# A change to a kernel

A Trainium2 kernel in raw Bass. Each change is traced through the code before it is run; then its result is given, and at the end why.

## The inputs

From the reference program:

~~~python
kernel_name = 'mk_hybrid_d1_jaxref_r8_621e21'
~~~

The reference program's inputs, by name, type and shape:

~~~text
L0_attn_a_q: float32 [4, 1024, 128]
L0_attn_a_w_qs: float32 [128, 1024]
L0_attn_a_w_ks: float32 [128, 1024]
L0_attn_a_w_vs: float32 [128, 1024]
L0_attn_a_w_rel_pos_k: float32 [192, 1024]
L0_attn_a_rel_embed_bias: float32 [1, 8, 1, 128]
L0_attn_a_rel_pos_bias: float32 [1, 8, 1, 128]
L0_attn_a_w_out: float32 [1024, 128]
L0_attn_a_b_out: float32 [128]
L0_attn_b_Wq: float32 [128, 128]
L0_attn_b_bq: float32 [128]
L0_attn_b_Wk: float32 [128, 8]
L0_attn_b_bk: float32 [8]
L0_attn_b_Wv: float32 [128, 8]
L0_attn_b_bv: float32 [8]
L0_attn_b_Wo: float32 [128, 128]
L0_attn_b_bo: float32 [128]
L0_ffn_Wg: float32 [8, 128]
L0_ffn_W1: float32 [8, 512, 128]
L0_ffn_b1: float32 [8, 512]
L0_ffn_Wo: float32 [128, 256]
L0_ffn_bo: float32 [128]
~~~

## The kernel

This version passes the check below. Parts that the changes do not touch are left out, as marked.

~~~python
import math
from contextlib import ExitStack
import numpy as np
import concourse.bass as bass
from concourse import mybir
from concourse.alu_op_type import AluOpType as ALU
F32 = mybir.dt.float32
F32R = mybir.dt.float32r
U32 = mybir.dt.uint32
ACT = mybir.ActivationFunctionType
AX = mybir.AxisListType.X
B, L, D = 4, 1024, 128
NT = B * L // 128
H, DK = 8, 128
NF = 96
E, FH = 8, 256
HB, DB = 16, 8
EPS_LN = 1e-5
# ... lines 19 to 25 stand in the diff
NQ = NTI // 4
NFT, NFL = 75, 64
NDUP = 128 - NFT
NFB = NFT + NFL - NDUP
NHC = B * H
# ... lines 31 to 45 stand in the diff
    return lambda b, bank: [("ln_stats", p, b), ("ln_total", p, b), ("ln_scale", p, b, 0), ("ln_turn", p, b, 0, bank),
                            ("ln_scale", p, b, 1), ("ln_turn", p, b, 1, bank)]
def gates(g, b):
    return [(u, g, b) for u in ("gt_logits", "gt_best", "gt_place", "gt_share", "gt_combine")]
# ... lines 50 to 110 left out
def plan_f(f):
    p = []
    side = splits(2 * f + 1)(B - 1, 7) + gates(f, B - 1) + ([] if f else [("b_prepare",)])
# ... lines 114 to 126 left out
    return p + [("f_merge", f, NT - 1), ("f_fin", f, NT - 1), ("f_proj", f, NT - 1)] + side
def spread(many, few, start=0):
    r, at = list(many[:start]), 0
    rest = many[start:]
    for i, m in enumerate(rest):
        r.append(m)
        upto = len(few) * (i + 1) // len(rest)
        r += few[at:upto]
        at = upto
# ... lines 136 to 150 stand in the diff
        m = prepare(n + 1)[:AHEAD]
        k = AHEAD // 3
# ... lines 153 to 160 stand in the diff
        r, prev = [], []
        price, pw = [], 0
# ... lines 163 to 170 stand in the diff
                    prev.append(("b_norm", b, g, ch))
        return r, prev, price
    out = first(0) + prepare(0) + chain(0)
    late, tail = splits(2)(B - 1, 7) + [("xb_bias", b) for b in range(B)], []
# ... lines 175 to 184 stand in the diff
        side = spread(side, late, 9) if side else late
        late = [("b_norm2", b, g, 1)]
        if g == 3:
            late += [(u, b, half) for half in range(2) for u in ("b_out", "b_out2")]
        if g == 0 and b:
            late += splits(3)(b - 1, 7) + gates(1, b - 1)
        total, goal, done, spent = sum(price), sum(cost(u) for u in side), 0, 0
# ... lines 192 to 203 stand in the diff
    return e.matmul(out, ll, rh, start=False, stop=True)
def over(ap, *pairs):
    return bass.AP(ap.tensor, ap.offset, [ap.ap[0], *[list(q) for q in pairs]])
class Program:
    def __init__(self, nc, dram):
        self.nc, self.dr = nc, dram
        self.ctx = ExitStack()
        with self.ctx as ctx:
            self.S = {n: ctx.enter_context(nc.semaphore(n)) for n in SIGNALS}
            self.d_x = [ctx.enter_context(nc.semaphore(f"d_x{b}")) for b in range(B)]
# ... lines 214 to 227 left out
    def memory(self):
        nc = self.nc
        keep = lambda n, s, d=F32: self.ctx.enter_context(nc.sbuf_tensor(n, s, d))
        self.ps = self.ctx.enter_context(nc.psum_tensor("ps", [128, 8, 512], F32))
        self.x = keep("x", [128, NT, 128])
        self.ident, self.maskq = keep("ident", [128, 128]), keep("maskq", [128, 512])
        self.iota, self.lowmask = keep("iota", [128, E]), keep("lowmask", [128, 2])
        self.xh, self.xl = keep("p_xh", [128, B * L], F32R), keep("p_xl", [128, B * L], F32R)
# ... lines 236 to 245 left out
        with ExitStack() as c:
            sb = lambda n, s, d=F32: c.enter_context(nc.sbuf_tensor("a_" + n, s, d))
# ... lines 248 to 262 left out
            self.bias = sb("bias", [128, 2, H])
# ... lines 264 to 270 left out
        sb = lambda n, s, d=F32: self.ctx.enter_context(nc.sbuf_tensor("r_" + n, s, d))
        self.Wh, self.Wl = sb("Wh", [128, E, 512], F32R), sb("Wl", [128, E, 512], F32R)
        self.oh, self.ol = sb("oh", [128, 2, 128], F32R), sb("ol", [128, 2, 128], F32R)
        self.fbo = sb("bo", [128, 128])
        self.y, self.yk = sb("y", [128, 2, 512]), sb("yk", [128, 2, 512])
        self.sig = self.y[:, :, :].rearrange("p a (c n) -> p (a c) n", c=2)
        self.gt = self.yk[:, :, :].rearrange("p a (c n) -> p (a c) n", c=2)
        self.acc, self.acc2 = sb("acc", [128, 2, FH]), sb("acc2", [128, 2, FH])
        self.ost = self.acc[:, 0, :].rearrange("p (k d) -> p k d", k=2)
        self.th, self.tl = sb("th", [128, 2, FH], F32R), sb("tl", [128, 2, FH], F32R)
        self.bwh, self.bwl = sb("wh", [128, 6, 128], F32R), sb("wl", [128, 6, 128], F32R)
# ... lines 282 to 294 stand in the diff
        with ExitStack() as c:
            self.w1st, self.w1r = (c.enter_context(nc.sbuf_tensor(n, [128, E, 512], F32)) for n in ("wst", "wr"))
        self.Q = sb("Q", [128, 2, 4, L], F32R)
    def sync(self, e):
        S, dr = self.S, self.dr
        xin = dr["q"].rearrange("(n p) d -> p n d", p=128)
        def weight_loads(h):
            hs = slice(128 * h, 128 * h + 128)
# ... lines 303 to 306 left out
        def bottom_row(out, name, sem, cs):
            v = dr[name][:, cs]
            e.dma_start(out[0:127, :], bass.AP(v.tensor, v.offset, [[0, 127], [1, cs.stop - cs.start]])).then_inc(sem, 16)
# ... lines 310 to 312 left out
        e.dma_start(self.bias[:, :, :], dr["bias_a"].rearrange("d (a h) -> d a h", a=2)).then_inc(S["d_bias"], 16)
# ... lines 314 to 319 left out
        e.dma_start(self.lowmask[:, :], dr["low"]).then_inc(S["d_low"], 16)
# ... lines 321 to 375 left out
        for b in range(B):
            e.wait_ge(S["f_out"], NT + 8 * b + 8)
            e.dma_start(xo[:, 8 * b:8 * b + 8, :], self.x[:, 8 * b:8 * b + 8, :]).then_inc(S["d_out"], 16)
        e.wait_ge(S["d_out"], 16 * B)
    def first_attention_done(self, e):
        S = self.S
        e.wait_ge(S["x_add"], NQ)
        e.wait_ge(S["g_done"], B - 1)
        e.wait_ge(S["out_mm"], NQ)
        e.wait_ge(S["g_mm"], B - 1)
        e.wait_ge(S["g_exp"], B - 1)
        for t in range(NTI - 4, NTI):
            e.wait_ge(self.d_rout[t % 4], 16 * (t // 4 + 1))
    def gpsimd(self, e):
        S = self.S
        cond = dict(pattern=[[-1, 128]], channel_multiplier=1, base=0)
        e.memset(self.ident[:, :], 0.0).then_inc(S["const"], 1)
        e.memset(self.maskq[:, :], 0.0).then_inc(S["const"], 1)
        e.wait_ge(S["const"], 2)
        e.affine_select(out=self.ident[:, :], in_=self.ident[:, :], compare_op=ALU.not_equal, fill=1.0,
                        **cond).then_inc(S["const"], 1)
        e.affine_select(out=self.maskq[:, 384:512], in_=self.maskq[:, 384:512], compare_op=ALU.is_ge, fill=NEG,
                        **cond).then_inc(S["const"], 1)
        e.iota(self.iota[:, :], pattern=[[1, E]], base=0, channel_multiplier=0,
               allow_small_or_imprecise_dtypes=True).then_inc(S["const"], 1)
        self.first_attention_done(e)
# ... lines 402 to 408 stand in the diff
                    n, k = u[2], u[3]
                    i, m = E * n + k, NT * f + n
                    s, at = n % 2, (3, 5, 6, 7).index(k)
                    e.wait_ge(S["f_gate"], 256 * f + i + 1)
                    if at:
                        e.wait_ge(S["pool_acc"], 4 * m + at)
                    e.tensor_tensor(self.acc2[:, s, :], self.acc2[:, s, :], self.gt[:, i % 4, :],
                                    ALU.add).then_inc(S["pool_acc"], 1)
            if f:
                break
# ... lines 419 to 431 stand in the diff
        self.tensor_attention_a(e)
        self.tensor_ffn(e, 0)
        self.tensor_attention_b(e)
        self.tensor_ffn(e, 1)
    def tensor_side(self, e, u):
        S, ps, free = self.S, self.ps, self.bank_free
        if u[0] == "ln_turn":
            _, p, b, half, bank = u
            n = 2 * ln_rank(p, b) + half + 1
            if n == 1:
                e.wait_ge(S["const"], 3)
# ... lines 443 to 449 left out
        elif u[0] == "gt_logits":
# ... lines 451 to 456 left out
            for k in range(8):
                cs = slice(L * b + 128 * k, L * b + 128 * k + 128)
# ... lines 459 to 461 left out
    def tensor_attention_a(self, e):
        S, ps, free = self.S, self.ps, self.bank_free
        xh, xl, ident = self.xh, self.xl, self.ident
        for u in self.plans[0]:
# ... lines 466 to 478 left out
            elif u[0] in ("u", "g"):
                qd, bank = u[1], u[-1]
                hc, half = qd // 2, qd % 2
                b, slot = hc // H, hc % 3
# ... lines 483 to 501 left out
            elif u[0] == "r":
                _, t, k = u
                I, qd, s = t % 8, t // 4, t // 4 % 2
# ... lines 505 to 521 left out
            elif u[0] == "s":
# ... lines 523 to 532 left out
                for k in range(2):
                    cs = slice(L * b + 512 * k, L * b + 512 * k + 512)
# ... lines 535 to 546 left out
            elif u[0] == "pv":
                _, qd, j = u
                slot, b = (8 * qd + j) % 3, qd // 16
# ... lines 550 to 559 left out
            elif u[0] == "out":
                _, qd, bank = u
                slot = qd // 2 % 3
                e.wait_ge(S["o_lo"], qd + 1)
                e.wait_ge(*free[bank])
                for k in range(4):
                    cs = slice(128 * k, 128 * k + 128)
# ... lines 567 to 570 left out
        free[6] = S["o_lo"], NQ
    def tensor_ffn(self, e, f):
        S, ps, free = self.S, self.ps, self.bank_free
        if f == 0:
            self.first_attention_done(e)
        for u in self.plans[1 + 2 * f]:
            if u[0] == "f":
                _, _, n, k = u
                i = E * n + k
                b, hb, cs = n // 8, ps[:, i % 4, :], slice(128 * n, 128 * n + 128)
# ... lines 581 to 601 left out
            elif u[0] == "f_proj":
                n = u[2]
                m, s, yb = NT * f + n, n % 2, ps[:, 6, 0:128]
                e.wait_ge(S["f_tlo"], m + 1)
                if m == 0:
                    e.wait_ge(S["wo_lo"], 1)
                e.wait_ge(*free[6])
                for k in range(2):
                    cs = slice(128 * k, 128 * k + 128)
                    e.matmul(yb, self.th[:, s, cs], self.oh[:, k, :], start=k == 0, stop=False)
                    e.matmul(yb, self.th[:, s, cs], self.ol[:, k, :], start=False, stop=False)
                    i = e.matmul(yb, self.tl[:, s, cs], self.oh[:, k, :], start=False, stop=k == 1)
                i.then_inc(S["f_proj"], 1)
                free[6] = S["f_out"], m + 1
            else:
                self.tensor_side(e, u)
    def tensor_attention_b(self, e):
        S, ps, free = self.S, self.ps, self.bank_free
        xh, xl, ident = self.xh, self.xl, self.ident
        nin = nmax = nst = nsh = ndiag = 0
# ... lines 622 to 681 stand in the diff
                off = max(0, 128 * (J - 4 * ch))
                got, masked = group_masks[b, g, ch, J]
                e.wait_ge(S["b_exp"], got)
                if J >= 4 * ch:
                    e.wait_ge(S["b_masked"], masked)
                if g == 0 and J == 4 * ch + 3:
                    e.wait_ge(S["b_vals"], b + 1)
                if J == 4 * ch + 3:
# ... lines 690 to 724 stand in the diff
        self.scalar_attention_a(e)
        self.scalar_ffn(e, 0)
        self.scalar_attention_b(e)
        self.scalar_ffn(e, 1)
    def scalar_side(self, e, u):
        S, ps = self.S, self.ps
# ... lines 731 to 733 left out
        elif u[0] == "ln_turn":
            _, p, b, half, bank = u
            cs = slice(L * b + 512 * half, L * b + 512 * half + 512)
            e.wait_ge(S["ln_t"], 2 * ln_rank(p, b) + half + 1)
            e.activation(self.xh[:, cs], ps[:, bank, :], ACT.Copy).then_inc(S["xn_hi"], 1)
            if p == 0:
                if b >= 2:
                    e.wait_ge(S["pv_mm"], 128 * (b - 1))
                e.activation(self.nath[:, b % 2, 4 * half:4 * half + 4, :], self.xn[:, :, :], ACT.Copy).then_inc(S["nat_hi"], 1)
        elif u[0] == "gt_place":
# ... lines 744 to 746 left out
            e.activation(self.pv2[:, :, :], self.pv2[:, :, :], ACT.Exp).then_inc(S["g_exp"], 1)
    def scalar_weights(self, e, h):
        S = self.S
# ... lines 750 to 753 left out
    def scalar_attention_a(self, e):
        S, ps = self.S, self.ps
        e.wait_ge(S["wg_diff"], 1)
        e.activation(self.wgh[:, :], self.wgs[:, :], ACT.Copy).then_inc(S["wg_hi"], 1)
        for u in self.plans[0]:
# ... lines 759 to 772 left out
            elif u[0] == "u":
                _, qd, side, bank = u
# ... lines 775 to 787 left out
            elif u[0] == "exp":
# ... lines 789 to 793 left out
                e.activation(w, w, ACT.Exp, bias=self.nm[:, t % 8:t % 8 + 1], scale=-1.0,
                             accum_out=self.ls[:, t % 16:t % 16 + 1]).then_inc(S["p_exp"], 1)
            elif u[0] == "t":
# ... lines 797 to 800 left out
                e.activation(self.Ph[:, n % 3, :], ps[:, 4 + n % 2, :], ACT.Copy).then_inc(S["p_hi"], 1)
            elif u[0] == "pv" and u[2] == 7:
# ... lines 803 to 806 left out
                e.activation(self.osh[:, :], ps[:, 6, :], ACT.Copy).then_inc(S["o_hi"], 1)
    def scalar_ffn(self, e, f):
        S, ps = self.S, self.ps
        if f == 0:
            self.first_attention_done(e)
            for k in range(E):
                if k % 2 == 0:
                    e.wait_ge(S["w1_even"], k // 2 + 1)
                else:
                    e.wait_ge(S["w1_odd"], k // 2 + 1)
                e.activation(self.Wh[:, k, :], self.w1st[:, k, :], ACT.Copy).then_inc(S["w1_hi"], 1)
            e.wait_ge(S["d_wo"], 16)
            e.activation(self.oh[:, :, :], self.ost, ACT.Copy).then_inc(S["wo_hi"], 1)
        for u in self.plans[1 + 2 * f]:
            if u[0] == "f":
# ... lines 822 to 838 stand in the diff
            else:
                self.scalar_side(e, u)
    def scalar_attention_b(self, e):
        S, ps = self.S, self.ps
# ... lines 843 to 880 stand in the diff
                if 4 * b + g:
# ... lines 882 to 890 stand in the diff
        self.steps = 0
        self.vector_attention_a(e)
# ... lines 893 to 898 left out
    def vector_side(self, e, u):
        S, ps, x = self.S, self.ps, self.x
        if u[0] == "ln_stats":
# ... lines 902 to 906 left out
            elif p == 2:
                e.wait_ge(S["f_out"], 8 * b + 8)
            else:
                e.wait_ge(S["b_out"], 2 * b + 2)
# ... lines 911 to 939 left out
        elif u[0] == "ln_turn":
            _, p, b, half, bank = u
            cs = slice(L * b + 512 * half, L * b + 512 * half + 512)
# ... lines 943 to 1004 left out
        S = self.S
# ... lines 1006 to 1031 left out
    def vector_attention_a(self, e):
        S, ps, x = self.S, self.ps, self.x
# ... lines 1034 to 1038 left out
        for u in self.plans[0]:
# ... lines 1040 to 1064 left out
            elif u[0] == "u":
                _, qd, side, bank = u
# ... lines 1067 to 1117 left out
    def vector_ffn(self, e, f):
        S, ps, x = self.S, self.ps, self.x
        if f == 0:
            self.first_attention_done(e)
            for k in range(E):
                if k % 2:
                    e.wait_ge(self.d_w1[k], 48)
                    e.tensor_tensor(self.w1st[:, k, :], self.w1st[:, k, :], self.w1r[:, k, :],
                                    ALU.subtract).then_inc(S["w1_odd"], 1)
                e.wait_ge(S["w1_hi"], k + 1)
                e.tensor_tensor(self.Wl[:, k, :], self.w1st[:, k, :], self.Wh[:, k, :].bitcast(F32),
                                ALU.subtract).then_inc(S["w1_lo"], 1)
            e.wait_ge(S["wo_hi"], 1)
            e.tensor_tensor(self.ol[:, :, :], self.ost, self.oh[:, :, :].bitcast(F32), ALU.subtract).then_inc(S["wo_lo"], 1)
        for u in self.plans[1 + 2 * f]:
            if u[0] == "f":
                _, _, n, k = u
                i, m, s = E * n + k, NT * f + n, n % 2
                first = k < 2
                dst = (self.acc, self.acc2)[k][:, s, :] if first else self.gt[:, i % 4, :]
                if k == 0:
                    if n % 8 == 0:
                        e.wait_ge(S["g_done"], 4 * f + n // 8 + 1)
                    if m == 0:
                        e.wait_ge(S["wo_lo"], 1)
                    if m >= 2:
# ... lines 1144 to 1161 stand in the diff
                if k in (2, 4):
                    e.wait_ge(S["f_gate"], 256 * f + i + 1)
                    if k == 4:
                        e.wait_ge(S["f_acc"], 2 * m + 1)
                    e.tensor_tensor(self.acc[:, s, :], self.acc[:, s, :], self.gt[:, i % 4, :],
                                    ALU.add).then_inc(S["f_acc"], 1)
            elif u[0] == "f_merge":
                n = u[2]
                m, s = NT * f + n, n % 2
                e.wait_ge(S["f_acc"], 2 * m + 2)
                e.wait_ge(S["pool_acc"], 4 * m + 4)
                e.tensor_tensor(self.acc[:, s, :], self.acc[:, s, :], self.acc2[:, s, :], ALU.add).then_inc(S["f_merge"], 1)
            elif u[0] == "f_fin":
                n = u[2]
                s = n % 2
                e.wait_ge(S["f_thi"], NT * f + n + 1)
                e.tensor_tensor(self.tl[:, s, :], ps[:, 4 + s, 0:256], self.th[:, s, :].bitcast(F32),
                                ALU.subtract).then_inc(S["f_tlo"], 1)
            elif u[0] == "f_proj":
# ... lines 1181 to 1184 left out
                if n % 8 == 0:
                    if f == 0:
                        e.wait_ge(S["x_add"], 2 * H * (n // 8 + 1))
                    else:
                        e.wait_ge(S["b_out"], 2 * (n // 8) + 2)
                self.step(e.scalar_tensor_tensor(x[:, n, :], self.fbo[:, :], self.csum[:, n:n + 1], x[:, n, :],
                                                 ALU.mult, ALU.add))
                e.wait_ge(S["dve_step"], self.steps)
# ... lines 1193 to 1207 stand in the diff
        S, ps, x = self.S, self.ps, self.x
        nin = nmax = 0
        for u in self.plans[2]:
            if u[0] == "xb_bias":
                b = u[1]
                if b == 0:
                    e.wait_ge(S["d_bvo"], 16)
                xs = x[:, 8 * b:8 * b + 8, :]
# ... lines 1216 to 1248 stand in the diff
                    e.wait_ge(S["b_init"], 4)
                if I == 7 and q == 0 and part == 0 and 4 * b + g >= 2:
                    e.wait_ge(S["b_nm"], 4 * b + g - 1)
                e.wait_ge(S["b_mmm"], nmax)
                if I // 4 == part:
                    e.tensor_tensor_reduce(
                        out=ps[:, k, 0:w], in0=ps[:, k, 0:w], in1=self.maskq[:, 512 - w:512], scale=1.0, scalar=-3e38,
                        op0=ALU.add, op1=ALU.max, accum_out=to).then_inc(S["b_max"], 1)
                else:
                    e.reduce_max(to, ps[:, k, 0:w], axis=AX).then_inc(S["b_max"], 1)
            elif u[0] == "b_shift":
                _, b, g = u
                n = 4 * b + g
                e.wait_ge(S["b_max"], 48 * n + 48)
                self.step(e.tensor_tensor(self.m4[:, :, :], self.mx[:, g % 2, :, :, 0], self.mx[:, g % 2, :, :, 1], ALU.max))
                e.wait_ge(S["dve_step"], self.steps)
                self.step(e.tensor_scalar(self.m4h[:, :, :], self.m4[:, :, :], -1.0, None, ALU.mult))
                if n:
                    e.wait_ge(S["b_nmt"], 2 * n)
                else:
                    e.wait_ge(S["b_init"], 4)
                e.wait_ge(S["dve_step"], self.steps)
                e.tensor_copy(self.NM[:, :, :, 24], self.m4h[:, :, :].bitcast(F32))
# ... lines 1272 to 1305 stand in the diff
def log_gamma(x):
    f = np.float32
    co = [676.520368121885098567009190444019, -1259.13921672240287047156078755283, 771.3234287776530788486528258894,
# ... lines 1309 to 1317 left out
def features():
# ... lines 1319 to 1330 left out
    pr = (np.exp((lu - ln).astype(f)) + f(1e-8)).astype(f)
    return np.concatenate([fe, fc, pr / pr.max(-1, keepdims=True)], -1).astype(f)
def kernel(**inputs):
# ... lines 1334 to 1344 left out
    def rows(w):
# ... lines 1346 to 1349 left out
    wq = rows(g["attn_b_Wq"].reshape(D, HB, DB)).reshape(D, 512)
    wk = rows(np.repeat(g["attn_b_Wk"][:, None, :], 4, 1)).reshape(D, 128)
    w_b = np.concatenate([wq, wk, g["attn_b_Wo"]], 1)
    bq = rows(g["attn_b_bq"].reshape(HB, DB)).reshape(4, 128)
    bk = rows(np.repeat(g["attn_b_bk"][None], 4, 0))
    bk[:, 24:26] = 1.0
# ... lines 1356 to 1363 stand in the diff
        "q": g["attn_a_q"].reshape(B * L, D),
        "wq_t": g["attn_a_w_qs"].T, "wk_t": g["attn_a_w_ks"].T, "wv_t": g["attn_a_w_vs"].T,
# ... lines 1366 to 1370 left out
        "bvo_b": np.concatenate([g["attn_b_bv"], g["attn_b_bo"]]), "low": low,
# ... lines 1372 to 1382 left out
~~~

## The check

Each version is built for the chip and then run in the instruction-level simulator with its race detector on. The run must end, and the outputs must be finite and agree with the reference within bounds. A version can fail by a data race, a semaphore race, a deadlock, NaN or inf, wrong values, a read of memory that it has not written, or a refusal by the build. The simulator fills memory that was never written with NaN and refuses most reads of bytes that still belong to an earlier tile.

## Change 1, to the kernel above

~~~diff
--- before.py
+++ after.py
@@ -19,7 +19,7 @@
 EPS_TOPK = 1e-9
 RW = 1152
 NSP = 9
-NP = 7
+NP = 4
 AHEAD = 15
 NEG = -1e30
 NTI = H * NT
@@ -31,15 +31,15 @@
 LN_RANK = {(0, 0): 0, (0, 1): 1, (1, 0): 2, (0, 2): 3, (1, 1): 4, (0, 3): 5, (1, 2): 6, (1, 3): 7}
 SC = float(DK) ** -0.5
 SIGNALS = (
-    "const pool_acc b_kzero b_masked w1_even "
+    "const pool_acc b_masked w1_even "
     "d_w d_tab d_tmask d_f0 d_low d_wg d_wgr d_bo d_bias d_wo d_bof d_wb d_wvb d_bq d_bvo d_out "
     "ln_t g_mm prod_mm u_mm ga_mm r_mm s_mm t_mm pv_mm out_mm "
     "f_mm f_tr f_proj b_pmm b_vmm b_mmm b_nmt b_smm b_pvmm b_ot0 b_ot1 b_at b_omm "
     "ln_sd g_exp wg_hi ws_hi wc_hi tab_hi u_hi ga_hi xn_hi nat_hi "
-    "r_act p_exp p_hi o_hi f_sig f_thi w1_hi wo_hi b_whi b_vhi b_y b_yh b_keys b_exp b_os b_ahi "
+    "r_act p_exp p_hi o_hi f_sig f_thi w1_hi wo_hi b_whi b_vhi b_yh b_exp b_os b_ahi "
     "dve_step ln_var ln_xn xn_lo nat_lo wg_diff wg_lo w_mixed ws_lo wc_lo tab_lo x_bias "
     "u_lo ga_lo o_lo r_dve s_add p_lo x_add g_lg g_sub g_done "
-    "f_gate f_acc f_merge f_tlo f_out w1_odd w1_lo wo_lo b_wlo b_vlo b_init b_y2 b_vals b_max "
+    "f_gate f_acc f_merge f_tlo f_out b_scaled w1_odd w1_lo wo_lo b_wlo b_vlo b_init b_y2 b_vals b_max "
     "b_nm b_q2 b_ao0 b_ao1 b_alo b_out xb_bias"
 ).split()
 def splits(p):
@@ -136,15 +136,13 @@
     return r
 def plan_b():
     def first(b):
-        keys = [[("b_keys", b, half, q) for q in range(4)] for half in range(2)]
-        return [("b_in", b, 4, 0), ("b_in", b, 4, 1), ("b_in2", b, 4, 0), ("b_in2", b, 4, 1)] + keys[0] + [
-            ("b_in", b, 0, 0), ("b_in", b, 0, 1), ("b_in2", b, 0, 0), ("b_in2", b, 0, 1)] + keys[1] + [("b_vals", b)]
+        return [("b_in", b, g, half) for g in (4, 0) for half in range(2)] + [("b_vals", b)]
     def prepare(n):
         if n > 15:
             return []
         b, g = n // 4, n % 4
-        m = [("b_max", b, g, I, q, part) for I in range(7, -1, -1) for q in range(4) for part in range(1 + I // 4)]
-        q = [(u, b, g + 1, half) for u in ("b_in", "b_in2") for half in range(2)] if g < 3 else first(b + 1) if b + 1 < B else []
+        m = [("b_max", b, g, I, q, part) for I in range(7, -1, -1) for part in range(1 + I // 4) for q in range(4)]
+        q = [("b_in", b, g + 1, half) for half in range(2)] if g < 3 else first(b + 1) if b + 1 < B else []
         return spread(m[:32], q) + m[32:]
     def chain(n):
         b, g = n // 4, n % 4
@@ -153,8 +151,8 @@
         return m[:k] + [("b_shift", b, g)] + m[k:2 * k] + [("b_shift2", b, g, 0)] + m[2 * k:] + [("b_shift2", b, g, 1)]
     def cost(u):
         if u[0] == "b_max":
-            return 65 + min(512, 128 * (u[3] + 1) - 512 * u[5])
-        return {"b_in": 640, "b_in2": 660, "b_keys": 500, "b_vals": 2600, "b_shift": 500, "b_shift2": 800, "ln_stats": 1600,
+            return 100 + min(512, 128 * (u[3] + 1) - 512 * u[5])
+        return {"b_in": 1300, "b_vals": 2600, "b_shift": 500, "b_shift2": 800, "ln_stats": 1600,
                 "ln_total": 900, "ln_scale": 1000, "ln_turn": 600, "gt_logits": 2600, "b_out2": 1300}.get(u[0], 600)
     def finish(n):
         b, g = n // 4, n % 4
@@ -163,8 +161,8 @@
         for ch in range(2):
             for J in range(4 * ch + 3, -1, -1):
                 w = 512 - max(0, 128 * (J - 4 * ch))
-                r += [("b_s", b, g, ch, J, q) for q in range(3)] + prev + [("b_s", b, g, ch, J, 3)]
-                price += [0.75 * w + 54] * 3 + [1.67 * pw] * len(prev[:1]) + [300] * len(prev[1:]) + [0.75 * w + 54]
+                r += [("b_s", b, g, ch, J, 0), ("b_s", b, g, ch, J, 1)] + prev
+                price += [1.6 * w + 80] * 2 + [1.67 * pw] * len(prev[:1]) + [300] * len(prev[1:])
                 pw = w
                 prev = [("b_pv", b, g, ch, J)]
                 if J == 0:
@@ -175,10 +173,10 @@
     for n in range(16):
         b, g = n // 4, n % 4
         main, end, price = finish(n)
-        main = main[:3] + tail + main[3:]
-        price = price[:3] + [500] * len(tail) + price[3:]
+        main = main[:2] + tail + main[2:]
+        price = price[:2] + [500] * len(tail) + price[2:]
         tail = end
-        k = main.index(("b_norm", b, g, 0)) + 6
+        k = main.index(("b_norm", b, g, 0)) + 4
         main.insert(k, ("b_norm2", b, g, 0))
         price.insert(k, 0)
         side = prepare(n + 1)[AHEAD:] + chain(n + 1) if n < 15 else []
@@ -192,12 +190,23 @@
         for i, u in enumerate(main):
             out.append(u)
             done += price[i]
-            while i >= 4 and side and spent * total < goal * done:
-                h = side.pop(0)
-                out.append(h)
-                spent += cost(h)
+            while i >= 2 and side and spent * total < goal * done:
+                for h in side[:2] if [v[0] for v in side[:2]] == ["b_max"] * 2 else side[:1]:
+                    out.append(side.pop(0))
+                    spent += cost(h)
         out += side
-    return out + tail + late
+    out += tail + late
+    ring, at, held, done = (0, 1, 7), 0, {}, []
+    for u in out:
+        shares = u[0] in ("b_in", "b_vals", "b_max", "b_shift2", "b_norm2", "b_out", "b_out2")
+        bank = ring[at % 3] if shares else 7 if u[0] in ("ln_turn", "gt_logits") else None
+        if bank in held:
+            done.append(held.pop(bank))
+        done.append(u + (bank,) if shares else u)
+        at += shares
+        if u[0] == "b_in":
+            held[bank] = ("b_in2",) + u[1:] + (bank,)
+    return done
 def mm3(e, out, lh, ll, rh, rl):
     e.matmul(out, lh, rh, start=True, stop=False)
     e.matmul(out, lh, rl, start=False, stop=False)
@@ -282,13 +291,14 @@
         self.wvst = sb("wvst", [128, DB])
         self.bvh, self.bvl = sb("vh", [128, DB], F32R), sb("vl", [128, DB], F32R)
         self.bq, self.bvo = sb("bq", [128, 6]), sb("bvo", [128, 136])
+        self.bl = sb("bl", [128, 5])
         self.yh = sb("yh", [128, 2, 512], F32R)
-        self.K, self.V = sb("K", [128, 2, 4, L], F32R), sb("V", [128, 2, 8, 32])
+        self.K, self.V = sb("K", [128, 2, L], F32R), sb("V", [128, 2, 8, 32])
         self.mx = sb("mx", [128, 2, 8, 4, 2])
         self.m4, self.m4h = sb("m4", [128, 8, 4]), sb("m4h", [128, 8, 4], F32R)
         self.NM = sb("NM", [128, 8, 4, 32])
-        self.P = sb("P", [128, NP, 512])
-        self.pst = self.P[:, 0:2, :].rearrange("p a n -> p (a n)")[:, 0:768].rearrange("p (k n) -> p k n", k=6)
+        self.P = sb("P", [128, NP, 2, 512])
+        self.pst = self.P[:, 0, :, :].rearrange("p a n -> p (a n)")[:, 0:768].rearrange("p (k n) -> p k n", k=6)
         self.os_, self.brl = sb("os", [128, 2, 512]), sb("rl", [128, 2, 4, 4])
         self.ao = sb("ao", [128, 2, 8, 128])
         self.ah, self.al = sb("ah", [128, 2, 512], F32R), sb("al", [128, 2, 512], F32R)
@@ -402,7 +412,6 @@
         for k in range(0, E, 2):
             e.wait_ge(self.d_w1[k], 48)
             e.tensor_tensor(self.w1st[:, k, :], self.w1st[:, k, :], self.w1r[:, k, :], ALU.subtract).then_inc(S["w1_even"], 1)
-        e.memset(self.K[:, :, :, :].bitcast(F32), 0.0).then_inc(S["b_kzero"], 1)
         for f in range(2):
             for u in self.plans[1 + 2 * f]:
                 if u[0] == "f" and u[3] in (3, 5, 6, 7):
@@ -419,13 +428,13 @@
             nst = 0
             for u in self.plans[2]:
                 if u[0] == "b_s":
-                    _, b, g, ch, J, q = u
-                    pt, nst = nst % NP, nst + 1
+                    _, b, g, ch, J, pr = u
+                    slot, nst = nst % NP, nst + 1
                     if J >= 4 * ch:
                         off = 128 * (J - 4 * ch)
                         e.wait_ge(S["b_exp"], nst)
-                        e.affine_select(out=self.P[:, pt, off:off + 128], in_=self.P[:, pt, off:off + 128],
-                                        compare_op=ALU.is_ge, fill=0.0, pattern=[[1, 128]], channel_multiplier=-1,
+                        e.affine_select(out=self.P[:, slot, :, off:off + 128], in_=self.P[:, slot, :, off:off + 128],
+                                        compare_op=ALU.is_ge, fill=0.0, pattern=[[0, 2], [1, 128]], channel_multiplier=-1,
                                         base=0).then_inc(S["b_masked"], 1)
     def tensor(self, e):
         self.bank_free = {}
@@ -622,60 +631,61 @@
         group_masks = {}
         for u in self.plans[2]:
             if u[0] == "b_in":
-                _, b, g, half = u
+                _, b, g, half, bank = u
                 cs = slice(L * b + 512 * half, L * b + 512 * half + 512)
                 if nin == 0:
                     e.wait_ge(S["b_wlo"], 1)
                     e.wait_ge(S["b_vlo"], 1)
-                    e.wait_ge(S["b_init"], 4)
+                    e.wait_ge(S["b_init"], 5)
                 if g == 4:
                     e.wait_ge(S["xn_lo"], 2 * ln_rank(2, b) + half + 1)
-                e.wait_ge(*free[7])
+                e.wait_ge(*free[bank])
                 nin += 1
-                mm3(e, ps[:, 7, :], self.bwh[:, g, :], self.bwl[:, g, :], xh[:, cs], xl[:, cs]).then_inc(S["b_pmm"], 1)
-                free[7] = S["b_y"], nin
+                mm3(e, ps[:, bank, :], self.bwh[:, g, :], self.bwl[:, g, :], xh[:, cs], xl[:, cs]).then_inc(S["b_pmm"], 1)
+                free[bank] = S["b_y2"], nin
             elif u[0] == "b_vals":
-                b = u[1]
-                e.wait_ge(*free[7])
+                _, b, bank = u
+                e.wait_ge(*free[bank])
                 for j in range(8):
                     cs = slice(L * b + 128 * j, L * b + 128 * j + 128)
-                    i = mm3(e, ps[:, 7, 8 * j:8 * j + 8], xh[:, cs], xl[:, cs], self.bvh[:, :], self.bvl[:, :])
+                    i = mm3(e, ps[:, bank, 8 * j:8 * j + 8], xh[:, cs], xl[:, cs], self.bvh[:, :], self.bvl[:, :])
                 i.then_inc(S["b_vmm"], 1)
-                free[7] = S["b_vals"], b + 1
+                free[bank] = S["b_vals"], b + 1
             elif u[0] == "b_max":
-                _, b, g, I, q, part = u
-                bank, nmax = nmax % 3, nmax + 1
-                w = min(512, 128 * (I + 1) - 512 * part)
+                _, b, g, I, q, part, bank = u
+                w, nmax = min(512, 128 * (I + 1) - 512 * part), nmax + 1
                 if I == 7 and q == 0 and part == 0:
                     e.wait_ge(S["b_y2"], 10 * b + 4 + 2 * g)
-                    if g == 0:
-                        e.wait_ge(S["b_keys"], 8 * b + 8)
                 e.wait_ge(*free[bank])
-                e.matmul(ps[:, bank, 0:w], self.Q[:, b % 2, g, 128 * I:128 * I + 128],
-                         self.K[:, b % 2, q, 512 * part:512 * part + w], start=True, stop=True).then_inc(S["b_mmm"], 1)
+                rows = slice(32 * q, 32 * q + 32)
+                e.matmul(ps[:, bank, 0:w], self.Q[rows, b % 2, g, 128 * I:128 * I + 128],
+                         self.K[rows, b % 2, 512 * part:512 * part + w], start=True, stop=True).then_inc(S["b_mmm"], 1)
                 free[bank] = S["b_max"], nmax
             elif u[0] == "b_shift2":
-                _, b, g, half = u
+                _, b, g, half, bank = u
                 if half == 0:
                     e.wait_ge(S["b_nm"], 4 * b + g + 1)
-                e.wait_ge(*free[7])
+                e.wait_ge(*free[bank])
                 for k in range(4):
-                    i = e.transpose(ps[:, 7, 128 * k:128 * k + 128],
+                    i = e.transpose(ps[:, bank, 128 * k:128 * k + 128],
                                     self.NM[:, 4 * half + k, :, :].rearrange("p q r -> p (q r)"), ident[:, :])
                 nsh += 1
                 i.then_inc(S["b_nmt"], 1)
-                free[7] = S["b_q2"], nsh
+                free[bank] = S["b_q2"], nsh
             elif u[0] == "b_s":
-                _, b, g, ch, J, q = u
+                _, b, g, ch, J, pr = u
                 off = max(0, 128 * (J - 4 * ch))
-                bank, nst = 3 + nst % 3, nst + 1
-                e.wait_ge(*free[bank])
+                nst += 1
                 e.wait_ge(S["b_q2"], 2 * (4 * b + g) + ch + 1)
-                e.matmul(ps[:, bank, off:512], self.K[:, b % 2, q, 128 * J:128 * J + 128],
-                         self.Q[:, b % 2, g, 512 * ch + off:512 * ch + 512], start=True, stop=True).then_inc(S["b_smm"], 1)
-                free[bank] = S["b_exp"], nst
+                for k in range(2):
+                    bank, rows = 2 + 2 * pr + k, slice(64 * pr + 32 * k, 64 * pr + 32 * k + 32)
+                    e.wait_ge(*free[bank])
+                    i = e.matmul(ps[:, bank, off:512], self.K[rows, b % 2, 128 * J:128 * J + 128],
+                                 self.Q[rows, b % 2, g, 512 * ch + off:512 * ch + 512], start=True, stop=True)
+                    free[bank] = S["b_exp"], nst
+                i.then_inc(S["b_smm"], 1)
                 ndiag += J >= 4 * ch
-                if q == 3:
+                if pr == 1:
                     group_masks[b, g, ch, J] = nst, ndiag
             elif u[0] == "b_pv":
                 _, b, g, ch, J = u
@@ -690,35 +700,35 @@
                     e.wait_ge(*free[6])
                 for q in range(4):
                     i = e.matmul(ps[32 * q:32 * q + 32, 6, off:512], self.V[:, b % 2, J, :],
-                                 self.P[:, (got - 4 + q) % NP, off:512], start=J == 4 * ch + 3, stop=J == 0,
+                                 self.P[:, (got - 2 + q // 2) % NP, q % 2, off:512], start=J == 4 * ch + 3, stop=J == 0,
                                  skip_group_check=True)
                 i.then_inc(S["b_pvmm"], 1)
                 free[6] = S["b_os"], 2 * (4 * b + g) + ch + 1
             elif u[0] == "b_norm2":
-                _, b, g, ch = u
+                _, b, g, ch, bank = u
                 e.wait_ge(S["b_os"], 2 * (4 * b + g) + ch + 1)
-                e.wait_ge(*free[7])
+                e.wait_ge(*free[bank])
                 for t in range(4):
-                    i = e.transpose(ps[:, 7, 128 * t:128 * t + 128], self.os_[:, ch, 128 * t:128 * t + 128], ident[:, :])
+                    i = e.transpose(ps[:, bank, 128 * t:128 * t + 128], self.os_[:, ch, 128 * t:128 * t + 128], ident[:, :])
                 i.then_inc(S[("b_ot0", "b_ot1")[ch]], 1)
-                free[7] = S[("b_ao0", "b_ao1")[ch]], 4 * b + g + 1
+                free[bank] = S[("b_ao0", "b_ao1")[ch]], 4 * b + g + 1
             elif u[0] == "b_out":
-                _, b, half = u
+                _, b, half, bank = u
                 e.wait_ge(S["b_ao0"], 4 * b + 4)
                 e.wait_ge(S["b_ao1"], 4 * b + 4)
-                e.wait_ge(*free[7])
+                e.wait_ge(*free[bank])
                 for k in range(4):
-                    i = e.transpose(ps[:, 7, 128 * k:128 * k + 128], self.ao[:, b % 2, 4 * half + k, :], ident[:, :])
+                    i = e.transpose(ps[:, bank, 128 * k:128 * k + 128], self.ao[:, b % 2, 4 * half + k, :], ident[:, :])
                 i.then_inc(S["b_at"], 1)
-                free[7] = S["b_alo"], 2 * b + half + 1
+                free[bank] = S["b_alo"], 2 * b + half + 1
             elif u[0] == "b_out2":
-                _, b, half = u
-                e.wait_ge(*free[7])
+                _, b, half, bank = u
+                e.wait_ge(*free[bank])
                 for k in range(4):
                     cs = slice(128 * k, 128 * k + 128)
-                    i = mm3(e, ps[:, 7, cs], self.ah[:, half, cs], self.al[:, half, cs], self.bwh[:, 5, :], self.bwl[:, 5, :])
+                    i = mm3(e, ps[:, bank, cs], self.ah[:, half, cs], self.al[:, half, cs], self.bwh[:, 5, :], self.bwl[:, 5, :])
                 i.then_inc(S["b_omm"], 1)
-                free[7] = S["b_out"], 2 * b + half + 1
+                free[bank] = S["b_out"], 2 * b + half + 1
             else:
                 self.tensor_side(e, u)
     def scalar(self, e):
@@ -822,17 +832,15 @@
                 _, _, n, k = u
                 i = E * n + k
                 e.wait_ge(S["f_mm"], 256 * f + i + 1)
-                if i >= 4:
+                if f or i >= 4:
                     e.wait_ge(S["f_gate"], 256 * f + i - 3)
-                elif f:
-                    e.wait_ge(S["b_y2"], 10 * B)
                 e.activation(self.sig[:, i % 4, :], ps[:, i % 4, FH:512], ACT.Sigmoid).then_inc(S["f_sig"], 1)
             elif u[0] == "f_fin":
                 n = u[2]
                 e.wait_ge(S["f_tr"], NT * f + n + 1)
                 e.activation(self.th[:, n % 2, :], ps[:, 4 + n % 2, 0:256], ACT.Copy).then_inc(S["f_thi"], 1)
             elif u[0] == "b_prepare":
-                e.wait_ge(S["d_wb"], 16)
+                e.wait_ge(S["b_scaled"], 1)
                 e.activation(self.bwh[:, :, :], self.pst, ACT.Copy).then_inc(S["b_whi"], 1)
                 e.wait_ge(S["d_wvb"], 16)
                 e.activation(self.bvh[:, :], self.wvst[:, :], ACT.Copy).then_inc(S["b_vhi"], 1)
@@ -843,38 +851,24 @@
         nin = nst = 0
         for u in self.plans[2]:
             if u[0] == "b_in":
-                g, k = u[2], nin % 2
-                e.wait_ge(S["b_pmm"], nin + 1)
-                if nin >= 2:
-                    e.wait_ge(S["b_y2"], nin - 1)
-                else:
-                    e.wait_ge(S["f_gate"], 256)
-                e.activation(self.y[:, k, :], ps[:, 7, :], ACT.Identity, bias=self.bq[:, g:g + 1],
-                             scale=DB ** -0.5 if g < 4 else 1.0).then_inc(S["b_y"], 1)
+                g, bank, k = u[2], u[4], nin % 2
                 nin += 1
-                e.wait_ge(S["b_y"], nin)
-                e.activation(self.yh[:, k, :], self.y[:, k, :], ACT.Copy).then_inc(S["b_yh"], 1)
-            elif u[0] == "b_keys":
-                _, b, half, q = u
-                if b == 0 and half == 0 and q == 0:
-                    e.wait_ge(S["b_kzero"], 1)
-                if q == 0:
-                    e.wait_ge(S["b_y2"], 10 * b + half + 1)
-                    if b >= 2 and half == 0:
-                        e.wait_ge(S["b_smm"], 48 * 4 * (b - 1))
-                os = slice(512 * half, 512 * half + 512)
-                e.activation(self.K[32 * q:32 * q + 32, b % 2, q, os], self.yk[32 * q:32 * q + 32, half, :],
-                             ACT.Copy).then_inc(S["b_keys"], 1)
+                m = 0 if g < 4 else 1
+                e.wait_ge(S["b_pmm"], nin)
+                if nin > 2:
+                    e.wait_ge(S["b_y2"], nin - 2)
+                e.activation(self.yh[:, k, :], ps[:, bank, :], ACT.Identity, bias=self.bl[:, g:g + 1],
+                             scale=self.lowmask[:, m:m + 1]).then_inc(S["b_yh"], 1)
             elif u[0] == "b_s":
-                _, b, g, ch, J, q = u
+                _, b, g, ch, J, pr = u
                 off = max(0, 128 * (J - 4 * ch))
-                pt, bank, nst = nst % NP, 3 + nst % 3, nst + 1
+                slot, bank, nst = nst % NP, 2 + 2 * pr, nst + 1
                 e.wait_ge(S["b_smm"], nst)
                 if nst > NP:
-                    e.wait_ge(S["b_pvmm"], (nst - 1 - NP) // 4 + 1)
+                    e.wait_ge(S["b_pvmm"], (nst - 1 - NP) // 2 + 1)
                 elif nst == 1:
                     e.wait_ge(S["b_wlo"], 1)
-                e.activation(self.P[:, pt, off:512], ps[:, bank, off:512], ACT.Exp).then_inc(S["b_exp"], 1)
+                e.activation(self.P[:, slot, :, off:512], ps[:, bank:bank + 2, off:512], ACT.Exp).then_inc(S["b_exp"], 1)
             elif u[0] == "b_norm":
                 _, b, g, ch = u
                 e.wait_ge(S["b_pvmm"], 12 * (4 * b + g) + (4 if ch == 0 else 12))
@@ -882,9 +876,9 @@
                     e.wait_ge(S[("b_ot0", "b_ot1")[ch]], 4 * b + g)
                 e.activation(self.os_[:, ch, :], ps[:, 6, :], ACT.Copy).then_inc(S["b_os"], 1)
             elif u[0] == "b_out":
-                _, b, half = u
+                _, b, half, bank = u
                 e.wait_ge(S["b_at"], 2 * b + half + 1)
-                e.activation(self.ah[:, half, :], ps[:, 7, :], ACT.Copy).then_inc(S["b_ahi"], 1)
+                e.activation(self.ah[:, half, :], ps[:, bank, :], ACT.Copy).then_inc(S["b_ahi"], 1)
             else:
                 self.scalar_side(e, u)
     def vector(self, e):
@@ -1144,18 +1138,16 @@
                         e.wait_ge(S["f_tr"], m - 1)
                 elif k == 1 and m >= 2:
                     e.wait_ge(S["f_merge"], m - 1)
-                elif k in (2, 3) and n:
+                elif k in (2, 3) and m:
                     e.wait_ge(S["pool_acc"], 4 * m - (1 if k == 2 else 0))
-                elif k == 4 and n:
+                elif k == 4 and m:
                     e.wait_ge(S["f_acc"], 2 * m)
-                elif k == 5 and n:
+                elif k == 5 and m:
                     e.wait_ge(S["pool_acc"], 4 * m - 2)
                 elif k == 6:
                     e.wait_ge(S["f_acc"], 2 * m + 1)
                 elif k == 7:
                     e.wait_ge(S["pool_acc"], 4 * m + 1)
-                if f and n == 0 and k > 1:
-                    e.wait_ge(S["b_keys"], 8 * B)
                 e.wait_ge(S["f_sig"], 256 * f + i + 1)
                 e.scalar_tensor_tensor(dst, ps[:, i % 4, 0:FH], self.comb[:, n, k:k + 1], self.sig[:, i % 4, :],
                                        ALU.mult, ALU.mult).then_inc(S["f_gate"], 1)
@@ -1193,15 +1185,21 @@
                 e.wait_ge(S["f_proj"], m + 1)
                 e.tensor_tensor(x[:, n, :], ps[:, 6, 0:128], x[:, n, :], ALU.add).then_inc(S["f_out"], 1)
             elif u[0] == "b_prepare":
+                e.wait_ge(S["d_wb"], 16)
+                e.tensor_scalar(self.pst[:, 0:4, :], self.pst[:, 0:4, :], DB ** -0.5, None, ALU.mult).then_inc(S["b_scaled"], 1)
                 e.wait_ge(S["b_whi"], 1)
                 e.tensor_tensor(self.bwl[:, :, :], self.pst, self.bwh[:, :, :].bitcast(F32), ALU.subtract).then_inc(S["b_wlo"], 1)
                 e.wait_ge(S["b_vhi"], 1)
                 e.tensor_tensor(self.bvl[:, :], self.wvst[:, :], self.bvh[:, :].bitcast(F32), ALU.subtract).then_inc(S["b_vlo"], 1)
                 e.wait_ge(S["d_bq"], 16)
+                e.wait_ge(S["d_low"], 16)
                 e.tensor_scalar(self.bq[:, 0:4], self.bq[:, 0:4], DB ** -0.5, None, ALU.mult).then_inc(S["b_init"], 1)
                 e.memset(self.NM[:, :, :, :], 0.0).then_inc(S["b_init"], 1)
                 e.memset(self.V[:, :, :, :], 1.0).then_inc(S["b_init"], 1)
                 e.memset(self.mx[:, :, :, :, :], NEG * 10).then_inc(S["b_init"], 1)
+                e.wait_ge(S["b_init"], 1)
+                e.tensor_scalar(self.bl[:, 0:4], self.bq[:, 0:4], self.lowmask[:, 0:1], None, ALU.mult)
+                e.tensor_scalar(self.bl[:, 4:5], self.bq[:, 4:5], self.lowmask[:, 1:2], None, ALU.mult).then_inc(S["b_init"], 1)
             else:
                 self.vector_side(e, u)
     def vector_attention_b(self, e):
@@ -1216,33 +1214,28 @@
                 e.wait_ge(S["f_out"], 8 * b + 8)
                 e.tensor_tensor(xs, xs, over(self.bvo[:, 8:136], (0, 8), (1, 128)), ALU.add).then_inc(S["xb_bias"], 1)
             elif u[0] == "b_in2":
-                _, b, g, half = u
+                _, b, g, half, bank = u
                 k, nin = nin % 2, nin + 1
-                os, m = slice(512 * half, 512 * half + 512), 0 if g < 4 else 1
-                dst = self.Q[:, b % 2, g, os] if g < 4 else self.yk[:, half, :]
-                if nin == 1:
-                    e.wait_ge(S["d_low"], 16)
-                    e.wait_ge(S["pool_acc"], 4 * NT)
-                if g == 4 and b:
-                    e.wait_ge(S["b_keys"], 8 * b - 4 + 4 * half)
-                if g == 0 and half == 0 and b >= 2:
-                    e.wait_ge(S["b_smm"], 48 * 4 * (b - 1))
+                os = slice(512 * half, 512 * half + 512)
+                dst = self.Q[:, b % 2, g, os] if g < 4 else self.K[:, b % 2, os]
+                if g == 4 and half == 0 and b >= 2:
+                    e.wait_ge(S["b_smm"], 24 * 4 * (b - 1))
                 e.wait_ge(S["b_yh"], nin)
-                e.scalar_tensor_tensor(dst, self.yh[:, k, :].bitcast(F32), self.lowmask[:, m:m + 1], self.y[:, k, :],
-                                       ALU.mult, ALU.add).then_inc(S["b_y2"], 1)
+                e.scalar_tensor_tensor(dst, ps[:, bank, :], self.bq[:, g:g + 1], self.yh[:, k, :].bitcast(F32),
+                                       ALU.add, ALU.subtract).then_inc(S["b_y2"], 1)
             elif u[0] == "b_vals":
-                b = u[1]
+                _, b, bank = u
                 if b >= 2:
                     e.wait_ge(S["b_pvmm"], 48 * (b - 1))
                 if b == 0:
                     e.wait_ge(S["b_init"], 4)
                     e.wait_ge(S["d_bvo"], 16)
                 e.wait_ge(S["b_vmm"], b + 1)
-                e.tensor_tensor(self.V[:, b % 2, :, 0:8], ps[:, 7, 0:64].rearrange("p (j d) -> p j d", d=8),
+                e.tensor_tensor(self.V[:, b % 2, :, 0:8], ps[:, bank, 0:64].rearrange("p (j d) -> p j d", d=8),
                                 over(self.bvo[:, 0:8], (0, 8), (1, 8)), ALU.add).then_inc(S["b_vals"], 1)
             elif u[0] == "b_max":
-                _, b, g, I, q, part = u
-                k, nmax = nmax % 3, nmax + 1
+                _, b, g, I, q, part, k = u
+                nmax += 1
                 w = min(512, 128 * (I + 1) - 512 * part)
                 to = self.mx[:, g % 2, I, q, part:part + 1]
                 if nmax == 1:
@@ -1272,34 +1265,34 @@
                 e.scalar_tensor_tensor(self.NM[:, :, :, 25], self.m4[:, :, :], -1.0, self.m4h[:, :, :].bitcast(F32),
                                        ALU.mult, ALU.subtract).then_inc(S["b_nm"], 1)
             elif u[0] == "b_shift2":
-                _, b, g, half = u
+                _, b, g, half, bank = u
                 os = slice(512 * half, 512 * half + 512)
                 e.wait_ge(S["b_nmt"], 2 * (4 * b + g) + half + 1)
-                e.tensor_tensor(self.Q[:, b % 2, g, os], ps[:, 7, :], self.Q[:, b % 2, g, os].bitcast(F32),
+                e.tensor_tensor(self.Q[:, b % 2, g, os], ps[:, bank, :], self.Q[:, b % 2, g, os].bitcast(F32),
                                 ALU.add).then_inc(S["b_q2"], 1)
             elif u[0] == "b_norm2":
-                _, b, g, ch = u
+                _, b, g, ch, bank = u
                 e.wait_ge(S[("b_ot0", "b_ot1")[ch]], 4 * b + g + 1)
                 if g == 0 and ch == 0 and b >= 2:
                     e.wait_ge(S["b_at"], 2 * (b - 1))
-                v = ps[:, 7, :].rearrange("p (t q r) -> p t q r", t=4, q=4)
+                v = ps[:, bank, :].rearrange("p (t q r) -> p t q r", t=4, q=4)
                 self.step(e.reciprocal(self.brl[:, ch, :, :], v[:, :, :, 8]))
                 e.wait_ge(S["dve_step"], self.steps)
                 dst = self.ao[:, b % 2, 4 * ch:4 * ch + 4, 32 * g:32 * g + 32].rearrange("p t (q d) -> p t q d", q=4)
                 e.tensor_tensor(dst, v[:, :, :, 0:8], over(self.brl[:, ch, :, :], (4, 4), (1, 4), (0, 8)),
                                 ALU.mult).then_inc(S[("b_ao0", "b_ao1")[ch]], 1)
             elif u[0] == "b_out":
-                _, b, half = u
+                _, b, half, bank = u
                 e.wait_ge(S["b_ahi"], 2 * b + half + 1)
-                e.tensor_tensor(self.al[:, half, :], ps[:, 7, :], self.ah[:, half, :].bitcast(F32),
+                e.tensor_tensor(self.al[:, half, :], ps[:, bank, :], self.ah[:, half, :].bitcast(F32),
                                 ALU.subtract).then_inc(S["b_alo"], 1)
             elif u[0] == "b_out2":
-                _, b, half = u
+                _, b, half, bank = u
                 n0 = 8 * b + 4 * half
                 if half == 0:
                     e.wait_ge(S["xb_bias"], b + 1)
                 e.wait_ge(S["b_omm"], 2 * b + half + 1)
-                e.tensor_tensor(x[:, n0:n0 + 4, :], ps[:, 7, :].rearrange("p (k d) -> p k d", k=4), x[:, n0:n0 + 4, :],
+                e.tensor_tensor(x[:, n0:n0 + 4, :], ps[:, bank, :].rearrange("p (k d) -> p k d", k=4), x[:, n0:n0 + 4, :],
                                 ALU.add).then_inc(S["b_out"], 1)
             else:
                 self.vector_side(e, u)
@@ -1356,8 +1349,8 @@
     bias_b = np.concatenate([bq, bk.reshape(1, 128), np.zeros((1, 128), np.float32)], 0).T
     low = np.zeros((128, 2), np.float32)
     for q in range(4):
-        low[32 * q + 8:32 * q + 16, 0] = -1.0
-        low[32 * q + 16:32 * q + 24, 1] = -1.0
+        low[32 * q + 8:32 * q + 16, 0] = 1.0
+        low[32 * q + 16:32 * q + 24, 1] = 1.0
     wg, w1 = g["ffn_Wg"].T, g["ffn_W1"].transpose(2, 0, 1).reshape(D, E * 512)
     wg_last, w1_last = (np.concatenate([w[D - 1:D], np.zeros_like(w[0:1])], 0) for w in (wg, w1))
     arrays = {
~~~

### Trace

1. The diff, hunk by hunk.
- `NP` goes 7 to 4, and each P slot now holds two heads.
- `SIGNALS` loses `b_kzero`, `b_y`, `b_keys` and gains `b_scaled`.
- `plan_b` drops `b_keys`, orders `b_max` by part then q, makes `b_s` a pair unit, and deals banks from `ring = (0, 1, 7)`; a `held` table places `b_in2`.
- Buffers: new `bl` [128,5]; `K` shrinks to [128,2,L]; `P` becomes [128,4,2,512]; `pst` is a view of slot 0.
- gpsimd loses the K memset, and its mask covers two heads.
- Tensor: a unit-supplied bank, 32-row matmuls, scores in banks 2 to 5, `b_init` 5.
- Scalar: `b_in` writes `yh` through `lowmask` and `bl`; `exp` reads two banks.
- Vector: weight scaling, `bl`, a new `b_in2`, ffn waits on `m`.
- Host: `low` becomes +1.

2. Space. P grows from 14336 to 16384 bytes per partition, `bl` adds 20 bytes, and K falls from 32768 to 8192. The total shrinks.

3. Values. Is the split of Q and K still right? `yh = Identity(ps * lowmask + bl)` gives rounded y on low rows and 0 elsewhere, with `bl = bq * lowmask`. Then `(ps + bq) - yh` leaves y on the other rows and the residue on low rows. Columns 0:4 of `pst` are scaled before the split, and the bias by the same factor. K rows 24 and 25 keep bias 1. The old code formed `y - yh` with mask -1, so the results agree.

4. Setup order. Vector waits `d_wb`, scales and raises `b_scaled`; scalar waits 1 and raises `b_whi`; vector waits that. There is no cycle. `bl` reads `bq` after `wait_ge(S["b_init"], 1)`, met by the first of four increments on one in-order queue. Tensor waits `b_init` 5, and scalar's first `b_in` waits `b_pmm` 1, so `bl` and `lowmask` are written by then; `d_low` is waited on by vector beforehand. Slot 0 holds all 768 columns of `pst`, and `exp` with `nst == 1` waits `b_wlo`. That holds.

5. P slots. Trip nst=5 reuses slot 0 and waits `b_pvmm >= (5-1-4)//2+1 = 1`; nst=6 also waits 1. Both old entries belong to the first `b_pv`. Middle trip nst=25 waits 11, and entry 21 belongs to `b_pv` number 11. `b_pv` reads `(got - 2 + q // 2) % 4`, so got=2 gives slots 0 and 1. `b_masked` counts `ndiag` per pair, as gpsimd increments per pair. Closed.

6. Score banks. pr=0 uses banks 2 and 3, pr=1 uses 4 and 5, each after `free[bank]`. `b_smm` rides the second matmul; the Trainium skill says matmuls complete in program order, so the first is done too. The four row tiles go to four banks.

7. K and Q reuse. `b_smm` advances 12*2=24 per group, so `24 * 4 * (b - 1)` at b=2 is 96, all of b=0. Q of g=0 is written later on the same queue, so the wait for K covers it. `b_y2` is 10 per b, so `10 * b + 4 + 2 * g` still names the right projection.

8. `held`. Can `b_in2` come out of order, breaking `nin` on vector? In first(0) the banks are 0, 1, 7, 0, 1, then `b_max` on 7 and 0; releases come in order a, b, c, d. Later, `spread(m[:32], q)` puts at least six `b_max` between two `b_in`, so a bank is reused before the next is held. A `ln_turn` on bank 7 then releases at most the one held unit. Scalar's third `b_in` waits `b_y2` 1, which vector reaches without it.

9. Which waits went with the shared bank 7? Formerly `b_out` set `free[7] = S["b_alo"], 2 * b + half + 1`, and `b_out2` followed with `e.wait_ge(*free[7])`. That wait protected the bank and also the operands `ah` and `al` that `b_out2` reads. Now `b_out2` has only `e.wait_ge(*free[bank])` with its own ring bank. Is `b_alo` still seen? If three or more shared units follow `b_out`, its bank is reused by or before `b_out2`, and that wait brings `b_alo`. With one or two it does not.

10. The middle case. At g == 3 `late` gets `b_out`, `b_out2` for both halves, spread into the next iteration's side of roughly fifty units after the first 9, so about nine units lie between neighbours, most of them `b_max`. The ring goes round, and a tensor wait on `b_alo` precedes `b_out2`. For b = 0, 1, 2 this closes.

11. The last case. At n=15 `side` is [] and becomes the old `late`. Then `late = [("b_norm2", 3, 3, 1)]` plus `b_out`, `b_out2` for half 0 and half 1. `out += tail + late` places them back to back. Calling the ring banks X, Y, Z: `b_norm2` takes X, `b_out` half 0 takes Y, `b_out2` half 0 takes Z, `b_out` half 1 takes X, `b_out2` half 1 takes Y.

12. Tensor at `b_out2` half 0 waits for Z's last user, a unit issued before this `b_norm2`, whose vector signal precedes `b_alo` 7. It then runs `mm3` on `self.ah[:, 0, cs]` and `self.al[:, 0, cs]`. Scalar writes `ah[:, 0]` only after `b_at` 7, and vector writes `al[:, 0]` after `b_ahi` 7. No wait stands between those writes and the reads. For half 1 bank Y carries `b_alo` 7, while half 1 needs 8, so it is open too. PSUM stays safe; the SBUF operands do not. The bytes hold b=2's values, so they are stale rather than unwritten.

13. The ffn hunks. For f=1, n=0, m=32, k=2 waits `pool_acc` 127, which the first ffn reaches (128). With `y` and `yk` no longer used by the attention, the dropped waits guarded nothing that remains. Sigmoid's `f_gate` wait at f=1, i=0 is 253, reached.

14. Weighing. The certain fault is the unordered read of `ah` and `al` by the last batch's `b_out2`, against the ScalarE and VectorE writes. Stale values would follow, but the race detector meets the unordered accesses first. The forecast is a data race.

Verdict before the run: it fails with a data race (chance of passing: 4 in 100).

### Result

The version deadlocked.

~~~text
DeadlockException: Deadlock detected!
simulate(): machine quiescent with 29 timeline(s) still parked — deadlock:
  core 0 I-15062: parked on SemWait { wait: SyncWait { sync_type: semaphore, id: 201, ant_name: Some("b_y2"), wait_mode: sem_ge_imm, wait_value: Some(4), wait_reg: None }, receive_overhead_ns: 12 }
  core 0 I-2135: parked on SemWait { wait: SyncWait { sync_type: semaphore, id: 193, ant_name: Some("f_out"), wait_mode: sem_ge_imm, wait_value: Some(40), wait_reg: None }, receive_overhead_ns: 0 }
  core 0 I-26963: parked on SemWait { wait: SyncWait { sync_type: semaphore, id: 133, ant_name: Some("b_pmm"), wait_mode: sem_ge_imm, wait_value: Some(5), wait_reg: None }, receive_overhead_ns: 4 }
  core 0 I-35304: parked on SemWait { wait: SyncWait { sync_type: semaphore, id: 135, ant_name: Some("b_mmm"), wait_mode: sem_ge_imm, wait_value: Some(1), wait_reg: None }, receive_overhead_ns: 7 }
[cut]
~~~

## Trying a fix

The printed part of the cut message has waits for `b_y2` 4, `f_out` 40, `b_pmm` 5 and `b_mmm` 1. The ring deals `first(0)` banks 0, 1, 7, 0, 1, and the first `b_max` bank 7. That `b_max` releases only `b_in2` (0, 0, 0); (0, 0, 1), held on bank 0, follows it. TensorE therefore waits for `b_y2` 4, while VectorE waits for `b_mmm` 1 before making the fourth increment. ScalarE waits for the fifth projection. `f_out` 40 is the output store waiting downstream. The `held` table set this off; step 8 checked only release order. A repair must release held units, in order, before a group's first `b_max`. The same lost ordering at `b_out2`, found in steps 9 to 12, needs an explicit `b_alo` wait.

~~~diff
--- before.py
+++ after.py
@@ -201,4 +201,7 @@
         shares = u[0] in ("b_in", "b_vals", "b_max", "b_shift2", "b_norm2", "b_out", "b_out2")
         bank = ring[at % 3] if shares else 7 if u[0] in ("ln_turn", "gt_logits") else None
+        if u[0] == "b_max" and u[3:] == (7, 0, 0):
+            done += held.values()
+            held.clear()
         if bank in held:
             done.append(held.pop(bank))
@@ -724,4 +727,5 @@
             elif u[0] == "b_out2":
                 _, b, half, bank = u
+                e.wait_ge(S["b_alo"], 2 * b + half + 1)
                 e.wait_ge(*free[bank])
                 for k in range(4):
~~~

Before the first `b_max`, `held` contains the third and fourth projections in insertion order, so VectorE reaches `b_y2` 4 without needing a maximum. Later groups have at least sixteen `b_max` units after their last projection, so the flush should find nothing there. The `b_alo` wait names a unit earlier in the plan and orders both operands, so it adds no cycle. Buffer sizes stay fixed. The remaining risk is a fault hidden behind the early deadlock, likely in a left-out line. Chance of passing: 77 in 100.

The patched version failed with a data race.

~~~text
RaceCondition: Single-core race (core 0)
WRITE(r_rl) without proper synchronization with prior op READ(r_rl) which is DVE instruction #4649, but this WRITE is only synchronized with DVE instructions through #4648.
Prior Instruction I-37602 : DVE TensorTensor wait:S[dve_step]>=325 out=[dt.float32@r_ao_set+1568:[[2048, 128], [128, 4], [1, 32]]] in=[dt.float32@ps_set+3584:[[4096, 128], [32, 16], [1, 8]], dt.float32@r_rl_set+16:[[32, 128], [1, 16], [0, 8]]] op=AluOpType.mult  update:S[b_ao1]++1
Current Instruction I-37604 : DVE Reciprocal wait:S[b_ot1]>=15 out=[dt.float32@r_rl_set+16:[[32, 128], [1, 16]]] in=[dt.float32@ps_set+8:[[4096, 128], [32, 16]]]  update:S[dve_step]++1
~~~

### A second try, on top of the first

The deadlock is gone, so the first cause was right, but its patch fell short: step 9's lost ordering also covered `brl`. `b_ot1` 15 names `b_norm2` (3, 2, 1), whose reciprocal overwrites `brl[:, 1]`; the prior `tensor_tensor`, writing `ao` offset 1568, is (3, 1, 1). `spread` puts a lone `late` unit last in trip 14's side, and trip 15's side holds only the next, so VectorE meets them consecutively. On shared bank 7, TensorE waited for the previous `b_ao1` before the transposes raising `b_ot1`. The ring lost that wait: the operands start at `ps` 3584 and 8, in banks 7 and 0. The repair must wait for `4 * b + g` on that half's `b_ao` signal; this covers both halves wherever units fall.

~~~diff
--- before.py
+++ after.py
@@ -1278,4 +1278,6 @@
                 _, b, g, ch, bank = u
                 e.wait_ge(S[("b_ot0", "b_ot1")[ch]], 4 * b + g + 1)
+                if 4 * b + g:
+                    e.wait_ge(S[("b_ao0", "b_ao1")[ch]], 4 * b + g)
                 if g == 0 and ch == 0 and b >= 2:
                     e.wait_ge(S["b_at"], 2 * (b - 1))
~~~

Each half raises its `b_ao` signal once per group, so `4 * b + g` is exactly the previous reader of the same `brl` half. That instruction stands earlier on the same VectorE queue, so the wait cannot deadlock. The run had reached group 14 of 15; what remains is the last group, the batch output with its `b_alo` wait, and the second feed-forward part. Their printed waits appear complete, and the left-out bank waits there are the main risk. Chance of passing: 83 in 100.

The patched version passed the check.

The run confirms that both waits and the early release build and pass together in the simulator; the patched version was not run on a chip. The patch cures the faults that the runs showed and keeps the ring, the paired heads and the smaller `K`. The `b_alo` wait was never tested alone, since neither failing run reached the last `b_out2`. The early release moves only one unit, `b_in2` (0, 0, 1), ahead of the first `b_max`; (0, 0, 0) already stood ahead of it. The `brl` wait names an earlier unit of the same queue. The gap at `b_out2` is not the deadlock's lost ordering: it came from the lost `free[7]` wait, not from the `held` table.

## Why change 1 failed

In two in-order queues, a wait for a count is reachable only if every increment it needs stands ahead of whatever the raising queue waits on in return. The rule comes from the code and the first message. Before the change the plan listed `b_in2` explicitly ahead of the maxima. A chip would hang too: the Trainium skill's page on debugging hangs names an unsatisfiable set of semaphore waits as a cause.

The second fault has its own rule, borne out by the race message: the check does not take a place on the same VectorE queue as proof that an earlier read has ended; it takes a wait for a completion, directly or through another engine, or an explicit drain. The `free[7]` wait gave that order as a side effect. With a rotating bank, each reused buffer needs some wait that still orders its reuse; a wait made for another buffer can serve, as the wait for `K` serves `Q` in step 7. The runs do not show whether a chip would overwrite `brl` too early.

The trace in hindsight. Step 8 went wrong. It dealt the banks correctly, "then `b_max` on 7 and 0; releases come in order a, b, c, d", but asked only whether the releases keep their order, not where d falls relative to the first `b_max`. Step 7 quoted `10 * b + 4 + 2 * g` and checked which projection it names, without setting the 4 against the `b_in2` units emitted by then.

Step 9 asked the right question, which waits went with the shared bank 7, but followed it only to `b_out2` and not to `brl` in `b_norm2`. Steps 9 to 12 describe a real gap by the code: nothing orders the last batch's `b_out2` units after the `b_alo` of their own half. The patched version closes it with an explicit wait, but no run showed that race, because the one run without that wait stopped at the first `b_max`. Step 14 ranked it first although it lies near the end of the plan, behind both faults.

To carry over. When a unit's position in a shared plan is decided by bank reuse, place it by hand against the first consumer that waits for its semaphore count on every queue: keeping the units in order among themselves does not show that the count is reachable. When a shared bank is split up, list every buffer that its wait also ordered, reuse on the same engine included.
